# A change to a kernel

A Trainium2 kernel in raw Bass. Each change is traced through the code before it is run; then its result is given, and at the end why.

## The inputs

From the reference program:

~~~python
kernel_name = 'mk_adj_resnorm_d4_adj_r2_df7eb8'
~~~

The reference program's inputs, by name, type and shape:

~~~text
x: float32 [64, 128, 128]
adj: int32 [64, 128, 128]
L0_gnn_W: float32 [128, 128]
L0_gnn_a: float32 [256]
L1_gnn_weight: float32 [3, 128, 128]
L1_gnn_w_ih: float32 [384, 128]
L1_gnn_w_hh: float32 [384, 128]
L1_gnn_b_ih: float32 [384]
L1_gnn_b_hh: float32 [384]
L2_gnn_W: float32 [128, 128]
L2_gnn_a: float32 [256]
L3_gnn_a0: float32 [128, 1]
L3_gnn_a1: float32 [128, 1]
L3_gnn_a2: float32 [128, 1]
L3_gnn_a3: float32 [128, 1]
L3_gnn_bias: float32 [128]
~~~

## The kernel

This version passes the check below. Parts that the changes do not touch are left out, as marked.

~~~python
from contextlib import ExitStack
import concourse.bass as bass
from concourse import mybir
F32 = mybir.dt.float32
F16 = mybir.dt.float16
BF16 = mybir.dt.bfloat16
U8 = mybir.dt.uint8
I32 = mybir.dt.int32
ALU = mybir.AluOpType
ACT = mybir.ActivationFunctionType
AX = mybir.AxisListType
P = 128
B = 64
GB = 4
NG = B // GB
PAIRS = NG // 2
GW = GB * P
LAYERS = 3
GATES = 3 * P
WS = 64.0
MASKED = -(2.0 ** 62)
EPS = 1e-5
CREDIT = 6
KINDS = 4
def at(g, back=0):
    return g + (1 - back + CREDIT)
ALL = at(NG - 1)
ALLP = at(PAIRS - 1)
DONE = 16 * PAIRS + 16
HALF_DONE = 8 * PAIRS + 16
RW, RI, RH, RL = 0, 2, 5, 8
NRAW = 11
def graph_kernel(nc, x, adj, W0, a0, wl, w_ih, w_hh, b_ih, b_hh, W2, a2, k0, k1, k2, k3, bias3, out):
    with ExitStack() as ctx:
        def sb(name, shape, dt):
            return ctx.enter_context(nc.sbuf_tensor(name, shape, dt))
        def sem(name):
            return ctx.enter_context(nc.semaphore(name))
        def sems(stage, names):
            return {n: sem(f"{stage}_{n}") for n in names.split()}
        X = sb("X", [P, NG, GB, P], F32)
        NP = sb("NP", [P, NG, 2, GW], F16)
        TP = sb("TP", [P, NG, 2, GW], F16)
        HT = sb("HT", [P, NG, GW], F32)
        A1 = sb("A1", [P, NG, GW], F16)
        Z2 = sb("Z2", [P, NG, GW], U8)
        CT = sb("CT", [P, NG, GW], U8)
        WK = sb("WK", [P, 16, GW], F32)
# ... lines 49 to 51 left out
        ones = sb("ones", [P, P], F32)
# ... lines 53 to 55 left out
        mhalf = sb("mhalf", [P, 1], F32)
# ... lines 57 to 59 left out
        WR = sb("WR", [P, 2, 2, P], F16)
        CW = sb("CW", [P, LAYERS, 2, GATES], F16)
        HW = sb("HW", [P, 2, GATES], F16)
# ... lines 63 to 68 left out
        ksum = sb("ksum", [P, NG], F32)
        kall = sb("kall", [P, 1], F32)
        other = sb("other", [P, 1], I32)
# ... lines 72 to 86 left out
        PS = ctx.enter_context(nc.psum_tensor("PS", [P, 8, GW], F32))
# ... lines 88 to 91 left out
        zer = prep[:, (2 * NRAW + 4) * P:(2 * NRAW + 5) * P]
        def Z0(g):
            return HT[:, g, 0:GW // 2].bitcast(F16)
        def b4(ap):
            return ap.rearrange("p (b n) -> p b n", b=GB)
        def flat(ap):
            return ap.rearrange("p b n -> p (b n)")
        def cols(b):
            return slice(b * P, (b + 1) * P)
        XS = [[WK[:, 0, :], WK[:, 1, :]], [WK[:, 14, :], WK[:, 15, :]]]
        Y = [[WK[:, 2, :], WK[:, 3, :]], [WK[:, 12, :], WK[:, 13, :]]]
        def ln_slots(S, h):
            return (XS[1 - h], Y[1 - h]) if S is L3 else (XS[h], Y[h])
        ADJ = [[WK[:, 4, :], WK[:, 5, :]], [WK[:, 10, :], WK[:, 11, :]]]
        def message(j, u):
            slot = 12 + (j % 2) * 2 + u
            return WK[:, slot, 0:GW // 2].bitcast(F16), WK[:, slot, GW // 2:GW].bitcast(F16)
# ... lines 109 to 117 left out
        s_ksum = sem("s_ksum")
        s_kred = sem("s_kred")
        s_other = sem("s_other")
        def slot_sems(name):
            return [[sem(f"{name}{h}{u}") for u in range(2)] for h in range(2)]
        s_adj = slot_sems("s_adj")
        s_x = slot_sems("s_x")
        s_out = slot_sems("s_out")
        NSMALL = 14
        TAIL = " y bn part mean agg pw rstd norm tr"
        I = sems("in", "a1 z0 z2 cat kt kev kq xs tr xth xtl")
        G0 = sems("g0", "e wh pt pv small leaky gmx nmx exp ptev whev rden xh xl tev ht" + TAIL)
        GR = sems("gr", "q rg zg hn gi tr r z qh ql hh hl t1 t2 n d zd h nev")
        L1 = sems("l1", "sum xth xtl shift z2f ztf" + TAIL)
        G2 = sems("g2", "e wh pt pv small leaky gmx nmx exp ptev whev rden ht ru neg eu relu res" + TAIL)
        L3 = sems("l3", "g e c small lk al pv xb shift xc" + TAIL)
        for S, stage in ((G0, "g0"), (L1, "l1"), (G2, "g2")):
            S["xc"] = slot_sems(f"{stage}_xc")
        L3["xc"] = s_out
        def credit(eng, S, names):
            for n in names.split():
                eng.sem_inc(S[n], CREDIT)
        def filled(eng, pairs, lag, body):
            first = lag + lag % 2
            for i in range(first):
                body(i, lambda k: k <= i)
            with eng.Fori(first // 2, pairs // 2) as i:
                for h in range(2):
                    body(i * 2 + h, lambda k: True)
        def drained(pairs, lag, body, between=()):
            for i in range(pairs, pairs + lag):
                body(i, lambda k: i - k < pairs)
                if i - pairs < len(between):
                    between[i - pairs]()
        def pipelined(eng, pairs, lag, body, between=()):
            filled(eng, pairs, lag, body)
            drained(pairs, lag, body, between)
        def pipelined2(eng, pairs, lag, body, start=0):
            first = lag + lag % 2
            for p in range(start, first):
                body(p, p % 2, lambda k: k <= p)
            with eng.Fori(first // 2, pairs // 2) as i:
                for h in range(2):
                    body(i * 2 + h, h, lambda k: True)
            for p in range(pairs, pairs + lag):
                body(p, p % 2, lambda k: p - k < pairs)
        def early(body, lag, p):
            assert p < lag + lag % 2
            return lambda: body(p, p % 2, lambda k: k <= p)
        def stored(p, h):
            return p * 8 + (16 - 8 * h)
        def gru_pipelined(eng, body):
            n, back = LAYERS * PAIRS, (LAYERS - 1) * PAIRS
            with eng.Fori(1, back // 2 + 1) as i:
                for h in range(2):
                    body(i * 2 + h, lambda k: True, True)
            with eng.Fori(back // 2 + 1, n // 2) as i:
                for h in range(2):
                    body(i * 2 + h, lambda k: True, False)
            for j in range(n, n + 2):
                body(j, lambda k: j - k < n, False)
        def gru_first(body):
            return [lambda j=j: body(j, lambda k: k <= j, False) for j in range(2)]
        block = ctx.enter_context(nc.Block())
        @block.sync
        def _(eng):
            for S in (G0, L1, G2, L3):
                for h in range(2):
                    for u in range(2):
                        eng.sem_inc(S["xc"][h][u], 16)
            xg = x.rearrange("(g b) n d -> g n b d", b=GB)
            ag = adj.rearrange("(g b) n m -> g n b m", b=GB)
            og = out.rearrange("(g b) n d -> g n b d", b=GB)
            with eng.Fori(0, PAIRS // 2) as i:
                for h in range(2):
                    for u in range(2):
                        g = i * 4 + (2 * h + u)
                        eng.wait_ge(I["a1"], at(g, 4))
                        eng.wait_ge(I["z2"], at(g, 4))
                        eng.wait_ge(I["z0"], at(g, 4))
                        eng.wait_ge(I["cat"], at(g, 4))
                        eng.dma_start(b4(ADJ[h][u]).bitcast(I32), ag[g]).then_inc(s_adj[h][u], 16)
                        eng.wait_ge(I["xs"], at(g, 4))
                        eng.dma_start(X[:, g], xg[g]).then_inc(s_x[h][u], 16)
            for S in (G0, G2):
                with eng.Fori(0, PAIRS) as i:
                    for u in range(2):
                        g = i * 2 + u
                        eng.wait_ge(S["norm"], at(g))
# ... lines 207 to 228 left out
        def _(eng):
            def mm(o, lhsT, rhs, start=True, stop=True):
                return eng.matmul(o, lhsT, rhs, start=start, stop=stop, skip_group_check=True)
            def pair_product(o, lh, ll, rh, rl, start=True):
                mm(o, lh, rh, start=start, stop=False)
                mm(o, lh, rl, start=False, stop=False)
                return mm(o, ll, rh, start=False, stop=True)
            def x_transpose(slot, bank):
                for b in range(GB):
                    last = eng.transpose(PS[:, bank, cols(b)], slot[:, cols(b)], idf[:])
                return last
# ... lines 240 to 260 left out
            with eng.Fori(0, PAIRS) as i:
                for u in range(2):
                    g = i * 2 + u
                    eng.wait_ge(I["cat"], at(g))
                    eng.wait_ge(I["kev"], at(g, 2))
                    bank = PS[:, u, 0:GW // 2].bitcast(F16)
                    slot = WK[:, 6 + u, 0:GW // 2].bitcast(F16)
                    for b in range(GB):
                        last = eng.transpose(bank[:, cols(b)], slot[:, cols(b)], idh[:])
                    last.then_inc(I["kt"], 1)
                    eng.wait_ge(I["xs"], at(g))
                    eng.wait_ge(I["xtl"], at(g, 2))
                    x_transpose(XS[0][u], 2 + u).then_inc(I["tr"], 1)
            eng.wait_ge(I["kq"], ALL)
            mm(PS[:, 7, 0:NG], ones[:], ksum[:]).then_inc(s_ksum, 1)
            def attention(S, G, masked, evacuated, first):
                lag = 3 if first else 4
                def round_(i, live):
                    if live(0):
                        for u in range(2):
                            g = i * 2 + u
                            eng.wait_ge(S["leaky"], at(g, 2))
                            mm(PS[:, u, :], maskI[:], masked(g), start=True, stop=False)
                            th, tl = TP[:, g, 0, :], TP[:, g, 1, :]
                            pair_product(PS[:, u, :], U2[:, G, 0, :], U2[:, G, 1, :], th, tl, start=False)
                            for b in range(GB):
                                last = pair_product(PS[:, u, cols(b)], TP[:, g, 0, cols(b)], TP[:, g, 1, cols(b)],
                                                    U1[:, G, 0, :], U1[:, G, 1, :], start=False)
                            last.then_inc(S["e"], 1)
                    if live(1):
                        for u in range(2):
                            g = (i - 1) * 2 + u
                            eng.wait_ge(S["exp"], at(g))
                            eng.wait_ge(S["ptev"], at(g, 2))
                            for b in range(GB):
                                last = eng.transpose(PS[:, 4 + u, cols(b)], WK[:, 6 + u, cols(b)], idf[:])
                            last.then_inc(S["pt"], 1)
                    if live(lag):
                        for u in range(2):
                            g = (i - lag) * 2 + u
                            eng.wait_ge(S["whev"], at(g, 2 - 2 * lag) if live(1) else ALL)
                            eng.wait_ge(S[evacuated], at(g, 2))
                            if first:
                                eng.wait_ge(S["xl"], at(g))
                                bank = PS[:, 2 + u, :].bitcast(F16)
                                for s in range(2):
                                    for b in range(GB):
                                        last = eng.transpose(bank[:, s * GW + b * P:s * GW + (b + 1) * P],
                                                             NP[:, g, s, cols(b)], idh[:])
                            else:
                                eng.wait_ge(S["norm"], at(g))
                                last = x_transpose(XS[0][u], 2 + u)
                            last.then_inc(S["tr"], 1)
                    if live(1):
                        for u in range(2):
                            g = (i - 1) * 2 + u
                            eng.wait_ge(S["ptev"], at(g))
                            eng.wait_ge(S["whev"], at(g))
                            eng.wait_ge(S["y" if first else "ru"], at(g, 2))
                            for b in range(GB):
                                last = mm(PS[:, 6 + u, cols(b)], WK[:, 8 + u, cols(b)], WK[:, 10 + u, cols(b)])
                            last.then_inc(S["pv"], 1)
                    if live(0):
                        for u in range(2):
                            g = i * 2 + u
                            eng.wait_ge(S["whev"], at(g, 2))
                            if live(lag):
                                eng.wait_ge(S[evacuated], at(g, 2 * lag))
                            for b in range(GB):
                                last = pair_product(PS[:, 2 + u, cols(b)], TP[:, g, 0, cols(b)], TP[:, g, 1, cols(b)],
                                                    WR[:, G, 0, :], WR[:, G, 1, :])
                            last.then_inc(S["wh"], 1)
                return round_
            def gru_round(j, live, back):
                for u in range(2):
                    if live(0):
                        t = j * 2 + u
                        g = (j % PAIRS) * 2 + u
                        eng.wait_ge(GR["nev"], at(t, NG) + NG)
                        eng.wait_ge(GR["ql"], at(t, 2))
                        for b in range(GB):
                            mm(PS[:, u, cols(b)], NP[:, g, 0, cols(b)], A1[:, g, cols(b)], start=True, stop=False)
                            last = mm(PS[:, u, cols(b)], NP[:, g, 1, cols(b)], A1[:, g, cols(b)], start=False, stop=True)
                        last.then_inc(GR["q"], 1)
                    if live(1):
                        t = (j - 1) * 2 + u
                        g = ((j - 1) % PAIRS) * 2 + u
                        l = (j - 1) // PAIRS
                        th, tl = TP[:, g, 0, :], TP[:, g, 1, :]
                        qh, ql = message(j - 1, u)
                        def gate(bank, k, state, message):
                            c = cols(k)
                            if state:
                                last = pair_product(PS[:, bank, :], HW[:, 0, c], HW[:, 1, c], th, tl)
                            if message:
                                last = pair_product(PS[:, bank, :], CW[:, l, 0, c], CW[:, l, 1, c], qh, ql, start=not state)
                            return last
                        eng.wait_ge(GR["hl"], at(t, NG) + NG)
                        eng.wait_ge(GR["ql"], at(t))
                        eng.wait_ge(GR["r"], at(t, 1))
                        gate(4, 0, True, True).then_inc(GR["rg"], 1)
                        eng.wait_ge(GR["t1"], at(t, 1))
                        gate(6, 2, True, False).then_inc(GR["hn"], 1)
                        eng.wait_ge(GR["t2"], at(t, 1))
                        gate(7, 2, False, True).then_inc(GR["gi"], 1)
                        eng.wait_ge(GR["z"], at(t, 1))
                        gate(5, 1, True, True).then_inc(GR["zg"], 1)
                    if back:
                        t = (j - 2) * 2 + u
                        g = ((j - 2) % PAIRS) * 2 + u
                        eng.wait_ge(GR["hl"], at(t) + NG)
                        eng.wait_ge(GR["nev"], at(t, 2) + NG)
                        bank = PS[:, 2 + u, :].bitcast(F16)
                        for s in range(2):
                            for b in range(GB):
                                last = eng.transpose(bank[:, s * GW + b * P:s * GW + (b + 1) * P],
                                                     TP[:, g, s, cols(b)], idh[:])
                        last.then_inc(GR["tr"], 1)
            def gru_1():
                eng.wait_ge(G0["y"], ALL)
                eng.wait_ge(G0["tev"], at(3))
                gru_first(gru_round)[1]()
            def gru_0():
                eng.wait_ge(G0["leaky"], ALL)
                gru_first(gru_round)[0]()
            eng.wait_ge(I["z0"], ALL)
            eng.wait_ge(I["kev"], ALL)
            eng.wait_ge(I["xtl"], ALL)
            pipelined(eng, PAIRS, 3, attention(G0, 0, Z0, "tev", True), (gru_0, gru_1))
            eng.wait_ge(G0["tev"], ALL)
            gru_pipelined(eng, gru_round)
            def l1_round(p, h, live):
                if live(0):
                    for u in range(2):
                        g = p * 2 + u
                        eng.wait_ge(GR["hl"], at(g) + LAYERS * NG)
                        eng.wait_ge(L1["y"], at(g, 2))
                        for b in range(GB):
                            mm(PS[:, u, cols(b)], TP[:, g, 0, cols(b)], idh[:], start=True, stop=False)
                            last = mm(PS[:, u, cols(b)], TP[:, g, 1, cols(b)], idh[:], start=False, stop=True)
                        last.then_inc(L1["sum"], 1)
                if live(2):
                    for u in range(2):
                        g = (p - 2) * 2 + u
                        eng.wait_ge(L1["norm"], at(g))
                        eng.wait_ge(L1["xtl"], at(g, 2))
                        x_transpose(XS[h][u], 2 + u).then_inc(L1["tr"], 1)
            pipelined2(eng, PAIRS, 2, l1_round)
            eng.wait_ge(L1["xtl"], ALL)
            eng.wait_ge(L1["z2f"], ALL)
            third_round = attention(G2, 1, lambda g: NP[:, g, 0, :], "ht", False)
            filled(eng, PAIRS, 4, third_round)
            def neighbours(g, u, weights):
                eng.wait_ge(L3["al"], at(g))
                eng.wait_ge(L3["y"], at(g, 2))
                for b in range(GB):
                    last = mm(PS[:, 4 + u, cols(b)], weights[:, cols(b)], X[:, g, b, :])
                last.then_inc(L3["pv"], 1)
# ... lines 419 to 431 left out
            def all_kinds(p, h, live):
                for u in range(2):
                    if live(0):
                        g = p * 2 + u
                        eng.wait_ge(L3["g"], at(g))
                        eng.wait_ge(L3["lk"], at(g, 1))
                        for k in range(KINDS):
                            for b in range(GB):
                                last = mm(PS[:, k, cols(b)], WK[:, 4 + k, cols(b)], HT[:, g, cols(b)])
                        last.then_inc(L3["e"], 1)
                        neighbours(g, u, WK[:, 10, :])
            def last_0():
                eng.wait_ge(G2["leaky"], ALL)
                eng.wait_ge(L1["ztf"], ALL)
                early(one_kind, 1, 0)()
            def last_1():
                for u in range(2):
                    eng.wait_ge(G2["xc"][0][u], 16 * 2 + 16)
                early(one_kind, 1, 1)()
            eng.wait_ge(s_other, 1)
            more = eng.value_load(other[0:1, 0:1], min_val=0, max_val=1)
            with eng.If(more == 0):
# ... lines 454 to 457 left out
            with eng.Else():
                drained(PAIRS, 4, third_round)
                eng.wait_ge(G2["ht"], ALL)
                eng.wait_ge(G2["y"], ALL)
                for u in range(2):
                    eng.wait_ge(G2["xc"][0][u], DONE)
                pipelined2(eng, PAIRS, 0, all_kinds)
        @block.scalar
        def _(eng):
            small = [(raw[:, 0:P], W0), (raw[:, P:2 * P], W2),
                     (raw[:, RI * P:RH * P].rearrange("p (c d) -> p c d", c=3), w_ih.rearrange("(c p) d -> p c d", p=P)),
                     (raw[:, RH * P:RL * P].rearrange("p (c d) -> p c d", c=3), w_hh.rearrange("(c p) d -> p c d", p=P)),
                     (raw[:, RL * P:NRAW * P].rearrange("p (c d) -> p c d", c=3), wl.rearrange("l p d -> p l d")),
                     (acol[:, 0:2], a0.rearrange("(c p) -> p c", p=P)), (acol[:, 2:4], a2.rearrange("(c p) -> p c", p=P)),
                     (bcol[:, 0:3], b_ih.rearrange("(c p) -> p c", p=P)), (bcol[:, 3:6], b_hh.rearrange("(c p) -> p c", p=P))]
            small += [(kcol[:, k:k + 1], v) for k, v in enumerate((k0, k1, k2, k3))]
            small += [(bias_all[:], bias3.rearrange("(a d) -> a d", a=1).to_broadcast([P, P]))]
            assert len(small) == NSMALL
            for dst, src in small:
                eng.dma_start(dst, src, allow_slow_non_contiguous=True).then_inc(s_w, 16)
            credit(eng, I, "cat xth kq")
            credit(eng, G0, "small exp ptev whev xh tev")
            credit(eng, GR, "r z qh hh n")
            credit(eng, L1, "xth ztf norm")
            credit(eng, G2, "small exp ptev ru eu ht")
            credit(eng, L3, "small al norm")
            eng.preload_act_table(ACT.Exp)
            def copy(o, i, scale=1.0):
                return eng.activation(o, i, ACT.Copy, scale=scale)
            eng.wait_ge(s_rawT, 1)
            copy(rawT[:, 0:NRAW * P], PS[:, 0:3, :].rearrange("p a b -> p (a b)")[:, 0:NRAW * P]).then_inc(s_rawTc, 1)
            eng.wait_ge(s_rawTc, 1)
# ... lines 490 to 498 left out
            def in_round(p, h, live):
                if live(0):
                    for u in range(2):
                        g = p * 2 + u
                        eng.wait_ge(s_adj[h][u], stored(p, h))
                        eng.wait_ge(I["kt"], at(g, 2))
                        copy(WK[:, 6 + u, 0:GW // 2].bitcast(F16), ADJ[h][u].bitcast(I32)).then_inc(I["cat"], 1)
                if live(1):
                    for u in range(2):
                        g = (p - 1) * 2 + u
                        eng.wait_ge(I["tr"], at(g))
                        copy(TP[:, g, 0, :], PS[:, 2 + u, :]).then_inc(I["xth"], 1)
                    for u in range(2):
                        g = (p - 1) * 2 + u
                        eng.wait_ge(I["kev"], at(g))
                        eng.wait_ge(I["kq"], at(g, 2))
                        eng.activation(WK[:, 8 + u, :], CT[:, g, :], ACT.Square, bias=mhalf[:, 0:1],
                                       accum_out=ksum[:, bass.ds(g, 1)]).then_inc(I["kq"], 1)
            pipelined2(eng, PAIRS, 1, in_round)
            def attention(S, first):
                def round_(i, live):
                    if live(0):
                        for u in range(2):
                            g = i * 2 + u
                            eng.wait_ge(S["e"], at(g))
                            eng.wait_ge(S["gmx"], at(g, 2))
                            eng.wait_ge(S["exp"], at(g, 2))
# ... lines 526 to 532 left out
                    if not first and live(4):
                        for u in range(2):
                            g = (i - 4) * 2 + u
                            eng.wait_ge(S["tr"], at(g))
                            copy(HT[:, g, :], PS[:, 2 + u, :]).then_inc(S["ht"], 1)
                    if first and live(3):
                        for u in range(2):
                            g = (i - 3) * 2 + u
                            eng.wait_ge(S["tr"], at(g))
                            copy(TP[:, g].rearrange("p s n -> p (s n)"), PS[:, 2 + u, :].bitcast(F16)).then_inc(S["tev"], 1)
                    if not first and live(2):
# ... lines 544 to 572 left out
                            g = (i - 1) * 2 + u
                            eng.wait_ge(S["pv"], at(g))
                            eng.wait_ge(S["y"], at(g, 2))
                            for b in range(GB):
                                k = u * GB + b
                                last = eng.activation(WK[:, 12 + u, cols(b)], PS[:, 6 + u, cols(b)], ACT.Identity,
                                                      scale=rden[:, k:k + 1])
                            last.then_inc(S["ru"], 1)
                return round_
            def gru_round(j, live, back):
                for u in range(2):
                    if live(0):
                        t = j * 2 + u
                        eng.wait_ge(GR["q"], at(t))
                        eng.wait_ge(GR["zg"], at(t, 4))
                        copy(message(j, u)[0], PS[:, u, :]).then_inc(GR["qh"], 1)
                    if live(1):
                        t = (j - 1) * 2 + u
                        eng.wait_ge(GR["rg"], at(t))
                        eng.wait_ge(GR["n"], at(t, 2))
                        eng.activation(WK[:, 8 + u, :], PS[:, 4, :], ACT.Sigmoid, bias=brz[:, 0:1], scale=1.0 / WS).then_inc(GR["r"], 1)
                    if live(1):
                        t = (j - 1) * 2 + u
                        eng.wait_ge(GR["t2"], at(t))
                        eng.wait_ge(GR["h"], at(t, 2))
                        eng.activation(WK[:, 6 + u, :], WK[:, 8 + u, :], ACT.Tanh, bias=bcol[:, 2:3], scale=1.0 / WS).then_inc(GR["n"], 1)
                    if live(2 - u):
                        t = (j - 1) * 2 + u - 1
                        g = ((j - 2 + u) % PAIRS) * 2 + (1 - u)
                        eng.wait_ge(GR["h"], at(t))
                        copy(TP[:, g, 0, :], HT[:, g, :]).then_inc(GR["hh"], 1)
                    if live(1):
                        t = (j - 1) * 2 + u
                        eng.wait_ge(GR["zg"], at(t))
                        eng.wait_ge(GR["zd"], at(t, 2))
                        eng.activation(WK[:, 4 + u, :], PS[:, 5, :], ACT.Sigmoid, bias=brz[:, 1:2], scale=1.0 / WS).then_inc(GR["z"], 1)
            def gru_0():
                eng.preload_act_table(ACT.Sigmoid)
                gru_first(gru_round)[0]()
            pipelined(eng, PAIRS, 3, attention(G0, True), (gru_0, gru_first(gru_round)[1]))
            gru_pipelined(eng, gru_round)
            def norm(S, p, h):
                new, y = ln_slots(S, h)
                eng.wait_ge(S["shift"], at(p))
                for u in range(2):
                    eng.wait_ge(S["xc"][h][u], stored(p, h))
                    for b in range(GB):
                        k = u * GB + b
                        last = eng.activation(new[u][:, cols(b)], y[u][:, cols(b)], ACT.Identity,
                                              bias=shift[:, h, k:k + 1], scale=rstd[:, h, k:k + 1])
                    last.then_inc(S["norm"], 1)
            def l1_round(p, h, live):
                if live(2):
                    for u in range(2):
                        g = (p - 2) * 2 + u
                        eng.wait_ge(L1["tr"], at(g))
                        copy(TP[:, g, 0, :], PS[:, 2 + u, :]).then_inc(L1["xth"], 1)
                if live(1):
                    eng.wait_ge(L1["tr"], at(p * 2 - 1, 4))
                    norm(L1, p - 1, 1 - h)
                if live(0):
                    for u in range(2):
                        g = p * 2 + u
                        eng.wait_ge(L1["sum"], at(g))
                        eng.activation(NP[:, g, 1, :], CT[:, g, :], ACT.Square, bias=mone[:, 0:1]).then_inc(L1["ztf"], 1)
            pipelined2(eng, PAIRS, 2, l1_round)
            eng.preload_act_table(ACT.Exp)
            third_round = attention(G2, False)
            filled(eng, PAIRS, 4, third_round)
            def edge_weights(g, scores, weights, used):
                eng.wait_ge(L3["lk"], at(g))
                eng.wait_ge(L3["pv"], at(g, used))
                eng.activation(weights, scores, ACT.Sigmoid).then_inc(L3["al"], 1)
            def one_kind(p, h, live):
                if live(0):
                    for u in range(2):
                        g = p * 2 + u
                        eng.wait_ge(L3["e"], at(g))
                        eng.wait_ge(L3["al"], at(g, 2))
                        copy(WK[:, 6 + u, :], PS[:, u, :], 0.2).then_inc(L3["small"], 1)
                if live(2):
                    norm(L3, p - 2, h)
                if live(0):
                    for u in range(2):
                        edge_weights(p * 2 + u, WK[:, 6 + u, :], WK[:, 10 + u, :], 2)
            def all_kinds(p, h, live):
                if live(0):
                    for u in range(2):
                        edge_weights(p * 2 + u, WK[:, 10, :], WK[:, 10, :], 1)
                if live(1):
                    norm(L3, p - 1, 1 - h)
            def last_0():
                eng.preload_act_table(ACT.Sigmoid)
                early(one_kind, 2, 0)()
# ... lines 667 to 682 left out
        def _(eng):
            def stt(o, a, s, b, op0, op1):
                return eng.scalar_tensor_tensor(out=o, in0=a, scalar=s, in1=b, op0=op0, op1=op1)
            tt = eng.tensor_tensor
            def ln_sums(S, p, h):
                for u in range(2):
                    eng.wait_ge(S["y"], at(p * 2 + u))
                    for b in range(GB):
                        last = eng.bn_stats(stats[:, h, u * GB + b, :], ln_slots(S, h)[1][u][:, cols(b)])
                last.then_inc(S["bn"], 1)
            def ln_parts(S, p, h):
                even_mean, even_sq, odd_mean, odd_sq = (stats[:, h, :, k] for k in (1, 2, 4, 5))
                eng.wait_ge(S["bn"], at(p))
                tt(mdif[:, h, :], even_mean, odd_mean, ALU.subtract)
                tt(msum[:, h, :], even_mean, odd_mean, ALU.add)
                tt(sq[:, h, :], even_sq, odd_sq, ALU.add).then_inc(S["part"], 1)
            def ln_square(S, p, h):
                eng.wait_ge(S["part"], at(p))
                stt(mdif2[:, h, :], mdif[:, h, :], P / 4.0, mdif[:, h, :], ALU.mult, ALU.mult)
                eng.tensor_scalar(mean[:, h, :], msum[:, h, :], 0.5, None, ALU.mult).then_inc(S["mean"], 1)
            def ln_total(S, p, h):
                eng.wait_ge(S["mean"], at(p))
                stt(pvar[:, h, :], sq[:, h, :], P * EPS, mdif2[:, h, :], ALU.add, ALU.add).then_inc(S["agg"], 1)
            def ln_stats(S, p, h):
                for part in (ln_sums, ln_parts, ln_square, ln_total):
                    part(S, p, h)
            def ln_norm(S, i):
                eng.wait_ge(S["rstd"], at(i))
                for u in range(2):
                    eng.wait_ge(S["xc"][0][u], i * 16 + 16)
                    for b in range(GB):
                        k = u * GB + b
                        last = eng.tensor_scalar(XS[0][u][:, cols(b)], Y[0][u][:, cols(b)], mean[:, 0, k:k + 1],
                                                 rstd[:, 0, k:k + 1], ALU.subtract, ALU.mult)
                    last.then_inc(S["norm"], 1)
            credit(eng, I, "a1 z2 z0 kev xtl")
            credit(eng, G0, "leaky gmx nmx rden y bn part mean agg norm")
            credit(eng, GR, "t1 t2 h ql hl nev")
            credit(eng, L1, "y bn part mean agg xtl z2f")
            credit(eng, G2, "leaky gmx nmx rden whev neg y bn part mean agg norm")
            credit(eng, L3, "g c lk y bn part mean agg")
            eng.sem_inc(GR["hl"], NG)
            eng.sem_inc(GR["nev"], NG)
            eng.memset(zer, 0.0).then_inc(s_b, 1)
            eng.wait_ge(s_w, 16 * NSMALL)
# ... lines 728 to 730 left out
            last.then_inc(s_abc, 1)
            tt(brz[:], bcol[:, 0:2], bcol[:, 3:5], ALU.add).then_inc(s_b, 1)
            eng.tensor_scalar(bhn[:], bcol[:, 5:6], WS, None, ALU.mult).then_inc(s_b, 1)
            eng.wait_ge(s_hi, 3)
            stt(WR[:, 0, 1, :], rawT[:, 0:P], WS, WR[:, 0, 0, :], ALU.mult, ALU.subtract).then_inc(s_lo, 1)
# ... lines 736 to 741 left out
            stt(U2[:, :, 1, :], prod[:, :, 1, :], WS, U2[:, :, 0, :], ALU.mult, ALU.subtract).then_inc(s_lo, 1)
            def in_round(p, h, live):
                if live(0):
                    for u in range(2):
                        g = p * 2 + u
                        a = ADJ[h][u].bitcast(I32)
                        eng.wait_ge(s_adj[h][u], stored(p, h))
                        eng.tensor_scalar(A1[:, g, :], a, 0.0, None, ALU.not_equal).then_inc(I["a1"], 1)
                        eng.tensor_scalar(Z2[:, g, :], a, 0.0, None, ALU.is_le).then_inc(I["z2"], 1)
                        eng.tensor_scalar(Z0(g), a, 0.0, None, ALU.is_equal).then_inc(I["z0"], 1)
                if live(1):
                    for u in range(2):
                        g = (p - 1) * 2 + u
                        eng.wait_ge(I["kt"], at(g))
                        eng.tensor_scalar(CT[:, g, :], PS[:, u, 0:GW // 2].bitcast(F16), KINDS + 1.0, 0.0, ALU.min, ALU.max).then_inc(I["kev"], 1)
                    for u in range(2):
                        g = (p - 1) * 2 + u
                        eng.wait_ge(I["xth"], at(g))
                        tt(TP[:, g, 1, :], PS[:, 2 + u, :], TP[:, g, 0, :], ALU.subtract).then_inc(I["xtl"], 1)
            pipelined2(eng, PAIRS, 1, in_round)
            eng.wait_ge(s_ksum, 1)
            eng.tensor_reduce(kall[:], PS[:, 7, 0:NG], AX.X, ALU.add).then_inc(s_kred, 1)
            eng.wait_ge(s_kred, 1)
            eng.tensor_scalar(other[:], kall[:], 0.25 * B * P * P, None, ALU.is_gt).then_inc(s_other, 1)
            def attention(S, first):
                def round_(i, live):
                    if live(0):
                        for u in range(2):
                            g = i * 2 + u
                            eng.wait_ge(S["small"], at(g))
                            eng.wait_ge(S["exp"], at(g, 2))
                            tt(WK[:, 4 + u, :], PS[:, u, :], WK[:, 4 + u, :], ALU.max).then_inc(S["leaky"], 1)
                        for u in range(2):
                            g = i * 2 + u
                            eng.wait_ge(S["leaky"], at(g))
                            eng.tensor_reduce(gmx[:, u * GB:(u + 1) * GB], b4(WK[:, 4 + u, :]), AX.X, ALU.max).then_inc(S["gmx"], 1)
                    if live(1):
                        eng.wait_ge(S["exp"], at(i * 2 - 1))
                        eng.reciprocal(rden[:], den[:]).then_inc(S["rden"], 1)
                    if live(0):
                        eng.wait_ge(S["gmx"], at(i * 2 + 1))
                        eng.tensor_scalar(nmx[:], gmx[:], -1.0 / WS, None, ALU.mult).then_inc(S["nmx"], 1)
                    if first:
                        if live(2):
                            eng.wait_ge(S["xl"], at((i - 2) * 2 + 1, 2))
                            ln_norm(S, i - 2)
                        if live(1):
                            eng.wait_ge(S["rden"], at(i - 1))
                            for u in range(2):
                                g = (i - 1) * 2 + u
                                eng.wait_ge(S["pv"], at(g))
                                eng.wait_ge(S["norm"], at(g, 2))
                                for b in range(GB):
                                    k = u * GB + b
                                    last = stt(Y[0][u][:, cols(b)], PS[:, 6 + u, cols(b)], rden[:, k:k + 1], X[:, g, b, :], ALU.mult, ALU.add)
                                last.then_inc(S["y"], 1)
                            ln_stats(S, i - 1, 0)
                    else:
                        if live(0):
                            for u in range(2):
                                g = i * 2 + u
                                eng.wait_ge(S["wh"], at(g))
                                eng.wait_ge(S["pv"], at(g, 2))
                                eng.tensor_scalar(WK[:, 10 + u, :], PS[:, 2 + u, :], 1.0 / WS, None, ALU.mult).then_inc(S["whev"], 1)
                        if live(3):
                            eng.wait_ge(S["tr"], at((i - 3) * 2 + 1, 2))
                            ln_norm(S, i - 3)
                        if live(2):
                            for u in range(2):
                                g = (i - 2) * 2 + u
                                eng.wait_ge(S["eu"], at(g))
                                eng.wait_ge(S["res"], at(g))
                                eng.wait_ge(S["norm"], at(g, 2))
                                stt(Y[0][u], WK[:, 14 + u, :], -1.0, WK[:, 12 + u, :], ALU.add, ALU.add).then_inc(S["y"], 1)
                            ln_stats(S, i - 2, 0)
                        if live(1):
                            for u in range(2):
                                g = (i - 1) * 2 + u
                                eng.wait_ge(S["ru"], at(g))
                                eng.tensor_scalar(WK[:, 14 + u, :], WK[:, 12 + u, :], 0.0, None, ALU.min).then_inc(S["neg"], 1)
                return round_
            def gru_round(j, live, back):
                for u in range(2):
                    if live(0):
                        t = j * 2 + u
                        eng.wait_ge(GR["qh"], at(t))
                        qh, ql = message(j, u)
                        tt(ql, PS[:, u, :], qh, ALU.subtract).then_inc(GR["ql"], 1)
                    if live(1):
                        t = (j - 1) * 2 + u
                        eng.wait_ge(GR["r"], at(t))
                        eng.wait_ge(GR["hn"], at(t))
                        stt(WK[:, 8 + u, :], PS[:, 6, :], bhn[:, 0:1], WK[:, 8 + u, :], ALU.add, ALU.mult).then_inc(GR["t1"], 1)
                        eng.wait_ge(GR["t1"], at(t))
                        eng.wait_ge(GR["gi"], at(t))
                        tt(WK[:, 8 + u, :], PS[:, 7, :], WK[:, 8 + u, :], ALU.add).then_inc(GR["t2"], 1)
                    if live(2 - u):
                        t = (j - 1) * 2 + u - 1
                        g = ((j - 2 + u) % PAIRS) * 2 + (1 - u)
                        eng.wait_ge(GR["zd"], at(t))
                        tt(HT[:, g, :], WK[:, 6 + (1 - u), :], WK[:, 10 + (1 - u), :], ALU.add).then_inc(GR["h"], 1)
                    if back:
                        t = (j - 2) * 2 + u
                        g = ((j - 2) % PAIRS) * 2 + u
                        eng.wait_ge(GR["tr"], at(t))
                        eng.tensor_copy(NP[:, g].rearrange("p s n -> p (s n)"), PS[:, 2 + u, :].bitcast(F16)).then_inc(GR["nev"], 1)
                    if live(2 - u):
                        t = (j - 1) * 2 + u - 1
                        g = ((j - 2 + u) % PAIRS) * 2 + (1 - u)
                        eng.wait_ge(GR["hh"], at(t))
                        tt(TP[:, g, 1, :], HT[:, g, :], TP[:, g, 0, :], ALU.subtract).then_inc(GR["hl"], 1)
            eng.wait_ge(I["tr"], ALL)
            pipelined(eng, PAIRS, 3, attention(G0, True), gru_first(gru_round))
            gru_pipelined(eng, gru_round)
            for u in range(2):
                eng.wait_ge(G0["xc"][0][u], DONE)
            def l1_round(p, h, live):
                if live(0):
                    for u in range(2):
                        g = p * 2 + u
                        eng.wait_ge(L1["sum"], at(g))
                        eng.wait_ge(L1["norm"], at(g, 4))
                        tt(Y[h][u], PS[:, u, :], flat(X[:, g]), ALU.add).then_inc(L1["y"], 1)
                    ln_sums(L1, p, h)
                    for u in range(2):
                        g = p * 2 + u
                        eng.tensor_copy(NP[:, g, 0, :], Z2[:, g, :]).then_inc(L1["z2f"], 1)
                    for part in (ln_parts, ln_square, ln_total):
                        part(L1, p, h)
                if live(2):
                    for u in range(2):
                        g = (p - 2) * 2 + u
                        eng.wait_ge(L1["xth"], at(g))
                        tt(TP[:, g, 1, :], PS[:, 2 + u, :], TP[:, g, 0, :], ALU.subtract).then_inc(L1["xtl"], 1)
            pipelined2(eng, PAIRS, 2, l1_round)
            for h in range(2):
                for u in range(2):
                    eng.wait_ge(L1["xc"][h][u], HALF_DONE)
            third_round = attention(G2, False)
            filled(eng, PAIRS, 3, third_round)
            def sums(p, h):
                for u in range(2):
                    g = p * 2 + u
                    eng.wait_ge(L3["xb"], at(g))
                    eng.wait_ge(L3["pv"], at(g))
                    eng.wait_ge(L3["norm"], at(g, 4))
                    tt(ln_slots(L3, h)[1][u], PS[:, 4 + u, :], WK[:, 8 + u, :], ALU.add).then_inc(L3["y"], 1)
                ln_stats(L3, p, h)
            def one_kind(p, h, live):
# ... lines 891 to 895 left out
                if live(0):
                    for u in range(2):
                        g = p * 2 + u
                        eng.wait_ge(G2["ht"], at(g))
                        eng.wait_ge(L3["e"], at(g, 2))
                        eng.tensor_scalar(WK[:, 4 + u, :], HT[:, g, :], kcol[:, 0:1], None, ALU.mult).then_inc(L3["g"], 1)
                if live(2):
                    sums(p - 2, h)
            def all_kinds(p, h, live):
                if live(0):
                    for u in range(2):
# ... lines 907 to 915 left out
                        done = g * steps + CREDIT
                        stt(sc, kinds, 1.0, PS[:, 0, :], ALU.is_equal, ALU.mult).then_inc(L3["c"], 1)
                        for k in range(1, KINDS):
                            stt(tmp, kinds, k + 1.0, PS[:, k, :], ALU.is_equal, ALU.mult).then_inc(L3["c"], 1)
# ... lines 920 to 965 left out
                        eng.tensor_copy(XS[0][u], flat(X[:, g])).then_inc(I["xs"], 1)
            def ln_rstd(S, p, h, shifted=False):
                eng.wait_ge(S["agg"], at(p))
                tt(ipow[:, h, :], pvar[:, h, :], half[:], ALU.pow).then_inc(S["pw"], 1)
                eng.wait_ge(S["pw"], at(p))
                if shifted:
                    tt(nrstd[:, h, :], ipow[:, h, :], nroot[:], ALU.mult)
                tt(rstd[:, h, :], ipow[:, h, :], rootp[:], ALU.mult).then_inc(S["rstd"], 1)
                if shifted:
                    eng.wait_ge(S["rstd"], at(p))
                    tt(shift[:, h, :], mean[:, h, :], nrstd[:, h, :], ALU.mult).then_inc(S["shift"], 1)
# ... lines 977 to 989 left out
            def gru_round(j):
                for u in range(2):
                    t = j * 2 + u
                    g = (j % PAIRS) * 2 + u
                    eng.wait_ge(GR["n"], at(t))
                    eng.wait_ge(GR["h"], at(t, 2))
                    tt(WK[:, 10 + u, :], HT[:, g, :], WK[:, 6 + u, :], ALU.subtract).then_inc(GR["d"], 1)
                    eng.wait_ge(GR["d"], at(t))
                    eng.wait_ge(GR["z"], at(t))
                    tt(WK[:, 10 + u, :], WK[:, 10 + u, :], WK[:, 4 + u, :], ALU.mult).then_inc(GR["zd"], 1)
# ... lines 1000 to 1017 left out
            def last_round(p, h, live):
                if live(0):
                    for u in range(2):
                        g = p * 2 + u
                        eng.wait_ge(L3["y"], at(g, 2))
                        tt(b4(WK[:, 8 + u, :]), X[:, g], bias_all[:, None, :].to_broadcast([P, GB, P]), ALU.add).then_inc(L3["xb"], 1)
                if live(1):
                    ln_rstd(L3, p - 1, 1 - h, shifted=True)
            def last_0():
                eng.wait_ge(G2["pv"], ALL)
                for u in range(2):
                    eng.wait_ge(G2["xc"][0][u], 16 + 16)
                early(last_round, 1, 0)()
# ... lines 1031 to 1034 left out
_INS = ['x', 'adj', 'L0_gnn_W', 'L0_gnn_a', 'L1_gnn_weight', 'L1_gnn_w_ih', 'L1_gnn_w_hh', 'L1_gnn_b_ih', 'L1_gnn_b_hh',
        'L2_gnn_W', 'L2_gnn_a', 'L3_gnn_a0', 'L3_gnn_a1', 'L3_gnn_a2', 'L3_gnn_a3', 'L3_gnn_bias']
_OUTS = [((B, P, P), 'float32')]
def kernel(**inputs):
# ... lines 1039 to 1044 left out
    for name in _INS:
        a = _np.ascontiguousarray(inputs[name])
        arrays[f"in_{name}_dram"] = a
        args.append(nc.dram_tensor(f"in_{name}_dram", a.shape, _mybir.dt.from_np(a.dtype), kind="ExternalInput").ap())
    for i, (shape, dtype) in enumerate(_OUTS):
        dt = _mybir.dt.from_np(_np.dtype(dtype))
        args.append(nc.dram_tensor(f"out_{i}_dram", shape, dt, kind="ExternalOutput").ap())
# ... lines 1052 to 1055 left out
~~~

## The check

Each version is built for the chip and then run in the instruction-level simulator with its race detector on. The run must end, and the outputs must be finite and agree with the reference within bounds. A version can fail by a data race, a semaphore race, a deadlock, NaN or inf, wrong values, a read of memory that it has not written, or a refusal by the build. The simulator fills memory that was never written with NaN and refuses most reads of bytes that still belong to an earlier tile.

## Change 1, to the kernel above

~~~diff
--- before.py
+++ after.py
@@ -24,6 +24,7 @@
 KINDS = 4
 def at(g, back=0):
     return g + (1 - back + CREDIT)
+LAST_ROUND = (LAYERS - 1) * PAIRS + 2
 ALL = at(NG - 1)
 ALLP = at(PAIRS - 1)
 DONE = 16 * PAIRS + 16
@@ -125,9 +126,9 @@
         s_out = slot_sems("s_out")
         NSMALL = 14
         TAIL = " y bn part mean agg pw rstd norm tr"
-        I = sems("in", "a1 z0 z2 cat kt kev kq xs tr xth xtl")
+        I = sems("in", "a1 z0 z2 cat kt kev xs tr xth xtl")
         G0 = sems("g0", "e wh pt pv small leaky gmx nmx exp ptev whev rden xh xl tev ht" + TAIL)
-        GR = sems("gr", "q rg zg hn gi tr r z qh ql hh hl t1 t2 n d zd h nev")
+        GR = sems("gr", "kq q rg zg hn gi tr r z qh ql hh hl t1 t2 n d zd h nev")
         L1 = sems("l1", "sum xth xtl shift z2f ztf" + TAIL)
         G2 = sems("g2", "e wh pt pv small leaky gmx nmx exp ptev whev rden ht ru neg eu relu res" + TAIL)
         L3 = sems("l3", "g e c small lk al pv xb shift xc" + TAIL)
@@ -167,15 +168,15 @@
         def stored(p, h):
             return p * 8 + (16 - 8 * h)
         def gru_pipelined(eng, body):
-            n, back = LAYERS * PAIRS, (LAYERS - 1) * PAIRS
+            n, back = LAYERS * PAIRS, LAST_ROUND - 2
             with eng.Fori(1, back // 2 + 1) as i:
                 for h in range(2):
                     body(i * 2 + h, lambda k: True, True)
             with eng.Fori(back // 2 + 1, n // 2) as i:
                 for h in range(2):
-                    body(i * 2 + h, lambda k: True, False)
+                    body(i * 2 + h, lambda k: True, False, True)
             for j in range(n, n + 2):
-                body(j, lambda k: j - k < n, False)
+                body(j, lambda k: j - k < n, False, True)
         def gru_first(body):
             return [lambda j=j: body(j, lambda k: k <= j, False) for j in range(2)]
         block = ctx.enter_context(nc.Block())
@@ -194,7 +195,6 @@
                         g = i * 4 + (2 * h + u)
                         eng.wait_ge(I["a1"], at(g, 4))
                         eng.wait_ge(I["z2"], at(g, 4))
-                        eng.wait_ge(I["z0"], at(g, 4))
                         eng.wait_ge(I["cat"], at(g, 4))
                         eng.dma_start(b4(ADJ[h][u]).bitcast(I32), ag[g]).then_inc(s_adj[h][u], 16)
                         eng.wait_ge(I["xs"], at(g, 4))
@@ -271,8 +271,6 @@
                     eng.wait_ge(I["xs"], at(g))
                     eng.wait_ge(I["xtl"], at(g, 2))
                     x_transpose(XS[0][u], 2 + u).then_inc(I["tr"], 1)
-            eng.wait_ge(I["kq"], ALL)
-            mm(PS[:, 7, 0:NG], ones[:], ksum[:]).then_inc(s_ksum, 1)
             def attention(S, G, masked, evacuated, first):
                 lag = 3 if first else 4
                 def round_(i, live):
@@ -331,7 +329,7 @@
                                                     WR[:, G, 0, :], WR[:, G, 1, :])
                             last.then_inc(S["wh"], 1)
                 return round_
-            def gru_round(j, live, back):
+            def gru_round(j, live, back, last=False):
                 for u in range(2):
                     if live(0):
                         t = j * 2 + u
@@ -406,6 +404,8 @@
                         eng.wait_ge(L1["xtl"], at(g, 2))
                         x_transpose(XS[h][u], 2 + u).then_inc(L1["tr"], 1)
             pipelined2(eng, PAIRS, 2, l1_round)
+            eng.wait_ge(GR["kq"], ALL)
+            mm(PS[:, 7, 0:NG], ones[:], ksum[:]).then_inc(s_ksum, 1)
             eng.wait_ge(L1["xtl"], ALL)
             eng.wait_ge(L1["z2f"], ALL)
             third_round = attention(G2, 1, lambda g: NP[:, g, 0, :], "ht", False)
@@ -475,9 +475,9 @@
             assert len(small) == NSMALL
             for dst, src in small:
                 eng.dma_start(dst, src, allow_slow_non_contiguous=True).then_inc(s_w, 16)
-            credit(eng, I, "cat xth kq")
+            credit(eng, I, "cat xth z0")
             credit(eng, G0, "small exp ptev whev xh tev")
-            credit(eng, GR, "r z qh hh n")
+            credit(eng, GR, "r z qh hh n kq")
             credit(eng, L1, "xth ztf norm")
             credit(eng, G2, "small exp ptev ru eu ht")
             credit(eng, L3, "small al norm")
@@ -510,10 +510,8 @@
                         copy(TP[:, g, 0, :], PS[:, 2 + u, :]).then_inc(I["xth"], 1)
                     for u in range(2):
                         g = (p - 1) * 2 + u
-                        eng.wait_ge(I["kev"], at(g))
-                        eng.wait_ge(I["kq"], at(g, 2))
-                        eng.activation(WK[:, 8 + u, :], CT[:, g, :], ACT.Square, bias=mhalf[:, 0:1],
-                                       accum_out=ksum[:, bass.ds(g, 1)]).then_inc(I["kq"], 1)
+                        eng.wait_ge(I["a1"], at(g))
+                        eng.activation(Z0(g), A1[:, g, :], ACT.Copy, bias=1.0, scale=-1.0).then_inc(I["z0"], 1)
             pipelined2(eng, PAIRS, 1, in_round)
             def attention(S, first):
                 def round_(i, live):
@@ -579,7 +577,7 @@
                                                       scale=rden[:, k:k + 1])
                             last.then_inc(S["ru"], 1)
                 return round_
-            def gru_round(j, live, back):
+            def gru_round(j, live, back, last=False):
                 for u in range(2):
                     if live(0):
                         t = j * 2 + u
@@ -591,6 +589,11 @@
                         eng.wait_ge(GR["rg"], at(t))
                         eng.wait_ge(GR["n"], at(t, 2))
                         eng.activation(WK[:, 8 + u, :], PS[:, 4, :], ACT.Sigmoid, bias=brz[:, 0:1], scale=1.0 / WS).then_inc(GR["r"], 1)
+                    if last:
+                        g = (j - LAST_ROUND) * 2 + u
+                        eng.wait_ge(GR["kq"], at(g, 2))
+                        eng.activation(WK[:, 2 + u, :], CT[:, g, :], ACT.Square, bias=mhalf[:, 0:1],
+                                       accum_out=ksum[:, bass.ds(g, 1)]).then_inc(GR["kq"], 1)
                     if live(1):
                         t = (j - 1) * 2 + u
                         eng.wait_ge(GR["t2"], at(t))
@@ -715,7 +718,7 @@
                         last = eng.tensor_scalar(XS[0][u][:, cols(b)], Y[0][u][:, cols(b)], mean[:, 0, k:k + 1],
                                                  rstd[:, 0, k:k + 1], ALU.subtract, ALU.mult)
                     last.then_inc(S["norm"], 1)
-            credit(eng, I, "a1 z2 z0 kev xtl")
+            credit(eng, I, "a1 z2 kev xtl")
             credit(eng, G0, "leaky gmx nmx rden y bn part mean agg norm")
             credit(eng, GR, "t1 t2 h ql hl nev")
             credit(eng, L1, "y bn part mean agg xtl z2f")
@@ -748,7 +751,6 @@
                         eng.wait_ge(s_adj[h][u], stored(p, h))
                         eng.tensor_scalar(A1[:, g, :], a, 0.0, None, ALU.not_equal).then_inc(I["a1"], 1)
                         eng.tensor_scalar(Z2[:, g, :], a, 0.0, None, ALU.is_le).then_inc(I["z2"], 1)
-                        eng.tensor_scalar(Z0(g), a, 0.0, None, ALU.is_equal).then_inc(I["z0"], 1)
                 if live(1):
                     for u in range(2):
                         g = (p - 1) * 2 + u
@@ -759,10 +761,6 @@
                         eng.wait_ge(I["xth"], at(g))
                         tt(TP[:, g, 1, :], PS[:, 2 + u, :], TP[:, g, 0, :], ALU.subtract).then_inc(I["xtl"], 1)
             pipelined2(eng, PAIRS, 1, in_round)
-            eng.wait_ge(s_ksum, 1)
-            eng.tensor_reduce(kall[:], PS[:, 7, 0:NG], AX.X, ALU.add).then_inc(s_kred, 1)
-            eng.wait_ge(s_kred, 1)
-            eng.tensor_scalar(other[:], kall[:], 0.25 * B * P * P, None, ALU.is_gt).then_inc(s_other, 1)
             def attention(S, first):
                 def round_(i, live):
                     if live(0):
@@ -820,7 +818,7 @@
                                 eng.wait_ge(S["ru"], at(g))
                                 eng.tensor_scalar(WK[:, 14 + u, :], WK[:, 12 + u, :], 0.0, None, ALU.min).then_inc(S["neg"], 1)
                 return round_
-            def gru_round(j, live, back):
+            def gru_round(j, live, back, last=False):
                 for u in range(2):
                     if live(0):
                         t = j * 2 + u
@@ -853,6 +851,7 @@
             eng.wait_ge(I["tr"], ALL)
             pipelined(eng, PAIRS, 3, attention(G0, True), gru_first(gru_round))
             gru_pipelined(eng, gru_round)
+            eng.wait_ge(GR["kq"], ALL)
             for u in range(2):
                 eng.wait_ge(G0["xc"][0][u], DONE)
             def l1_round(p, h, live):
@@ -874,6 +873,10 @@
                         eng.wait_ge(L1["xth"], at(g))
                         tt(TP[:, g, 1, :], PS[:, 2 + u, :], TP[:, g, 0, :], ALU.subtract).then_inc(L1["xtl"], 1)
             pipelined2(eng, PAIRS, 2, l1_round)
+            eng.wait_ge(s_ksum, 1)
+            eng.tensor_reduce(kall[:], PS[:, 7, 0:NG], AX.X, ALU.add).then_inc(s_kred, 1)
+            eng.wait_ge(s_kred, 1)
+            eng.tensor_scalar(other[:], kall[:], 0.25 * B * P * P, None, ALU.is_gt).then_inc(s_other, 1)
             for h in range(2):
                 for u in range(2):
                     eng.wait_ge(L1["xc"][h][u], HALF_DONE)
~~~

### Trace

1. The diff, hunk by hunk.
 - `LAST_ROUND = (LAYERS - 1) * PAIRS + 2`, a new constant.
 - `kq` leaves dictionary `I` and joins `GR`.
 - `gru_pipelined` takes `back` from `LAST_ROUND - 2` and passes a fourth argument `True` in the late rounds.
 - Sync loses its `I["z0"]` wait before the `ADJ` load.
 - PE: the `kq` wait and the `ksum` matmul into bank 7 move from before G0 to after the L1 loop. `gru_round` gains `last=False`.
 - Scalar credits `z0` and `GR["kq"]`. `in_round` now writes `Z0(g)` from `A1`. The Square with `accum_out` moves to the GRU and writes `WK[:, 2 + u, :]`.
 - Vector loses the `z0` credit and op, waits `GR["kq"]` before L1, and computes `kall` and `other` after L1.

2. Constants: NG = 16, PAIRS = 8, so LAST_ROUND = 18. In `gru_pipelined`, n = 24 and back = 16. The first Fori has i = 1..8, j = 2..17. The second has i = 9..11, j = 18..23 with last True. The tail has j = 24, 25 with last True. That gives 8 rounds and g = (j-18)*2+u: j=18 gives 0,1; j=21 gives 6,7; j=25 gives 14,15. All 16 columns of `ksum` are written once.

3. Count of `GR["kq"]`. Scalar credits 6. For g=0 the wait is at(0,2)=5, met by 6. For g=7 the wait is 12; the value after g=0..6 is 13, so it is met with g=5 complete. For g=15 the wait is 20, requiring g=13. ALL = 22 = 6+16. PE and vector both wait for ALL, which only the last of scalar's ordered increments can reach.

4. Does the new parameter `last` clash with a local? In PE `gru_round`, `last = mm(...)` overwrites it, but PE never tests the argument and assigns before each use. Scalar `gru_round` tests `if last:` and assigns no `last` in its body, so u=1 sees the same True. Vector never uses it. `gru_first` passes three arguments and the default applies. GpSimd's `gru_round(j)` takes one argument; how it is looped is left out.

5. `Z0`. The old value was `a == 0`; A1 is `a != 0` as 0 or 1 in F16, so `-1.0 * A1 + 1.0` gives exactly the same. The wait `I["a1"]` at(g) precedes the read: for g=0 it is 7, i.e. credit 6 plus the first `a1`. A1 is not rewritten by any printed line. The trips: live(1) at p=1..8 covers g=0..15. `z0` reaches 6+16=22, and PE's `eng.wait_ge(I["z0"], ALL)` needs 22. Credit and increments are now both on scalar.

6. Is the operand form legal? Input F16 in SBUF, output F16 in SBUF through a bitcast of HT's first 1024 bytes per group, func Copy with immediate bias and scale. The Trainium skill's ScalarE page gives `func(scale * in + bias)` with immediates allowed; its tables page notes that id 128 and its neighbours get Copy-type operand handling, without saying an immediate bias is dropped. The existing `copy` already passes an immediate scale. A small uncertainty about the bias remains.

7. Is the ADJ slot reused too early without the `z0` wait? ADJ readers are now `a1` and `z2` on vector and `cat` on scalar. Sync still waits for `a1`, `z2` and `cat` at(g,4). The dropped wait belonged to a removed reader.
 After the input phase WK 4/5 are overwritten by G0 `small`. Scalar reaches that through `S["e"]`, which PE raises after `I["kev"]` ALL. The last `kev`, at vector p=8, is issued after `z2` of g=15 at p=7. VectorE is stated to be strict FIFO, and its next op does not start until the pipe empties. The reads are over.

8. CT read in the GRU: the `kev` wait on scalar was removed. Who orders CT's write now? PE waits `I["kev"]` ALL before G0, scalar waits PE's `G0["e"]`, and j=18 lies far behind. CT is complete.

9. Destination `WK[:, 2 + u, :]`, which is Y[0][u]. Earlier users are G0: vector `stt` writes it, `bn_stats` and `ln_norm` read it. At j=18 scalar has waited `GR["h"]` values that vector raises after all G0 work. GRU slots in printed lines are 4..11 and messages 12..15, so 2 and 3 are idle. Next user: vector's L1 `tt(Y[h][u], ...)`. Vector waits `GR["kq"]` ALL after the GRU, so the write-after-write is closed. Same-engine repeats on one slot are spaced by at(g,2). GpSimd's left-out lines could touch slot 2, but the printed ones do not.

10. Deadlock from that vector wait? Scalar's final `kq` at j=25 needs only rounds up to 25. Scalar's `hh` there waits `h`, raised by vector at j=25 before it leaves `gru_pipelined`. No L1 event is needed. It ends.

11. Old use of WK 8+u in the input phase is gone. Did PE's old `kq` ALL wait order something else? Banks 0/1 are covered by `kev` ALL, banks 2/3 by `xtl` ALL, and `xtl` itself follows `xth`. `cat`'s write to WK 6+u is read by `kt`, ahead of `kev`. Nothing relied on it alone.

12. Bank 7. The GRU's last access is vector's `t2` read. PE in L1 waits `GR["hl"]` at(g)+48, up to all groups, before the matmul, so that read is done. L1 uses banks 0..3 only. The matmul with default start=True writes 16 columns. Vector waits `s_ksum` and reads bank 7. The next bank 7 write is G2 `pv`, u=1, at i=1. It waits `S["whev"]` at(1), raised by vector in `third_round`, behind the reduce; vector even waits `s_kred` first. Bank 7 is never shared.

13. Does delaying `other` stall anyone? PE's `value_load` comes after `filled(G2)`; vector raises `s_other` before its own G2 rounds. PE issues the matmul after its whole L1 loop, which vector's L1 loop needs in full, so there is no cycle: vector leaves L1, waits `s_ksum`, and PE's path to it needs only `kq`. Where scalar and vector load `other` is left out; one that loaded it before L1 work that vector needs would hang, but the branch only selects the L3 form.

14. `accum_out` per group and the threshold `0.25 * B * P * P` are unchanged, and `mhalf` was already read earlier before this move. Vector's `HALF_DONE` waits follow and are independent of it.

15. Weighing up: no fault follows from the printed lines. The riskiest new access is the scratch write to WK 2/3, closed by vector's `eng.wait_ge(GR["kq"], ALL)` before L1; the second is bank 7, closed by `whev` at(1). What remains is the immediate bias on Copy and the left-out readers of `other`. The forecast is that the version passes.

Verdict before the run: it passes the check (chance of passing: 88 in 100).

### Result

The version passed the check.

## Why change 1 passed

A near version failed with a data race:

~~~text
RaceCondition: Single-core race (core 0)
WRITE(WK) without proper synchronization with prior op WRITE(WK) which is Activation instruction #468, but this WRITE is only synchronized with Activation instructions through #467.
Prior Instruction I-6102 : ACT Activation wait:S[gr_kq]>=19 out=[dt.float32@WK_set+1024:[[8192, 128], [1, 512]], dt.float32@ksum_set+14:[[16, 128], [1, 1]]] in=[dt.uint8@CT_set+7168:[[8192, 128], [1, 512]], dt.float32@mhalf_set:[[1, 128], [1, 1]], 1, 0] func=ActivationFunctionType.Square  update:S[gr_kq]++1
[cut]
~~~

From that version to this one:

~~~diff
--- before.py
+++ after.py
@@ -590,4 +590,9 @@
                         eng.wait_ge(GR["n"], at(t, 2))
                         eng.activation(WK[:, 8 + u, :], PS[:, 4, :], ACT.Sigmoid, bias=brz[:, 0:1], scale=1.0 / WS).then_inc(GR["r"], 1)
+                    if last:
+                        g = (j - LAST_ROUND) * 2 + u
+                        eng.wait_ge(GR["kq"], at(g, 2))
+                        eng.activation(WK[:, 2 + u, :], CT[:, g, :], ACT.Square, bias=mhalf[:, 0:1],
+                                       accum_out=ksum[:, bass.ds(g, 1)]).then_inc(GR["kq"], 1)
                     if live(1):
                         t = (j - 1) * 2 + u
@@ -605,9 +610,4 @@
                         eng.wait_ge(GR["zd"], at(t, 2))
                         eng.activation(WK[:, 4 + u, :], PS[:, 5, :], ACT.Sigmoid, bias=brz[:, 1:2], scale=1.0 / WS).then_inc(GR["z"], 1)
-                    if last:
-                        g = (j - LAST_ROUND) * 2 + u
-                        eng.wait_ge(GR["kq"], at(g, 2))
-                        eng.activation(WK[:, 2 + u, :], CT[:, g, :], ACT.Square, bias=mhalf[:, 0:1],
-                                       accum_out=ksum[:, bass.ds(g, 1)]).then_inc(GR["kq"], 1)
             def gru_0():
                 eng.preload_act_table(ACT.Sigmoid)
@@ -852,4 +852,5 @@
             pipelined(eng, PAIRS, 3, attention(G0, True), gru_first(gru_round))
             gru_pipelined(eng, gru_round)
+            eng.wait_ge(GR["kq"], ALL)
             for u in range(2):
                 eng.wait_ge(G0["xc"][0][u], DONE)
~~~

The change lets scalar write scratch into `WK[:, 2 + u, :]` in the last GRU rounds. That is `Y[0][u]`, which vector's first L1 `tt(Y[h][u], PS[:, u, :], flat(X[:, g]), ALU.add)` overwrites. That `tt` waits `L1["sum"]` and the pre-credited `L1["norm"]`, and neither mentions the Square. Vector's added `eng.wait_ge(GR["kq"], ALL)` supplies the order: ALL is 22, six credits plus sixteen Squares.

In the near version the Square stood at the end of the `u` body and vector had no `kq` wait. The message's instruction waits `gr_kq>=19` and writes `ksum_set+14` and `WK_set+1024`, so it is g = 14, j = 25, u = 0, slot 2. There scalar's `hh` copy for t = 47 was issued before it. Vector waits that `hh`, likely the #467 of the message, while the Square is #468. The unnamed later WRITE is likely the first L1 `tt`.

Moving the Square ahead of `hh` puts g = 14 under that wait, but g = 15 (u = 1, slot 3) still follows the last `hh`. The ALL wait covers both; the move alone is not run. The deciding rule, that another engine's overwrite must wait for the last write, comes from the message; the wait comes from the code.

On a chip. No chip run of this version is shown, and a pass in the simulator leaves that open.

The trace in hindsight. The forecast was right. Step 9 decided it, by closing the WK 2/3 overwrite with vector's ALL wait; step 3's counts (19 for g = 14 by the same formula) fit the message. Two false statements, neither decisive. Step 6, "id 128 and its neighbours get Copy-type operand handling": the tables page gives ids 4, 128 and 129 Prelu, Copy and Reciprocal handling. Step 7, "its next op does not start until the pipe empties": the VectorE page says an instruction that is not held starts earlier. The pass settles, for build and simulator only, the doubt over the immediate bias on Copy. Steps 4, 7, 9 and 13 touch left-out lines; step 13's "the branch only selects the L3 form" was a guess for the engines whose load is not printed, and the run ended.

To carry over. When scratch work moves into the last rounds of a loop, take its final trip and check that the next engine to overwrite that slot waits for something that covers that work's last write, as its own semaphore at its full count does, since an earlier-issued instruction's semaphore does not cover it.
